# A change to a kernel

A Trainium2 kernel in raw Bass. Each change is traced through the code before it is run; then its result is given, and at the end why.

## The inputs

From the reference program:

~~~python
kernel_name = 'mk_seq_preln_d1_jaxref_r8_be3f04'
_drawn_inputs = setup_inputs
def setup_inputs(seed: int=0):
    np.random.seed(seed)
    _w = jnp.asarray
    def _L0_attn_setup():
        import jax, jax.numpy as jnp
        import numpy as np
        D_INNER, DT_RANK, D_STATE = (256, 64, 16)
        B_SZ, L = (2, 128)
        key = jax.random.key(seed)
        ks = jax.random.split(key, 4)
        x = jax.random.normal(ks[0], (B_SZ, L, D_INNER), dtype=jnp.float32)
        W_xproj = jax.random.normal(ks[1], (DT_RANK + 2 * D_STATE, D_INNER), dtype=jnp.float32) * (1.0 / np.sqrt(D_INNER))
        W_dt = jax.random.normal(ks[2], (D_INNER, DT_RANK), dtype=jnp.float32) * (1.0 / np.sqrt(DT_RANK))
        b_dt = jax.random.normal(ks[3], (D_INNER,), dtype=jnp.float32) * 0.01
        A_log = jnp.log(jnp.broadcast_to(jnp.arange(1, D_STATE + 1, dtype=jnp.float32), (D_INNER, D_STATE)))
        D = jnp.ones((D_INNER,), dtype=jnp.float32)
        return {'x': x, 'W_xproj': W_xproj, 'W_dt': W_dt, 'b_dt': b_dt, 'A_log': A_log, 'D': D}
    _L0_attn_in = _L0_attn_setup()
    def _L0_ffn_setup():
        import jax, jax.numpy as jnp
        import numpy as np
        B, S, D_IN, D_OUT, E = (4, 128, 256, 256, 32)
        MASK_DENSITY = 0.3
        THRESH = 0.5
        key = jax.random.key(seed)
        k_x, k_w, k_m, k_r = jax.random.split(key, 4)
        x = jax.random.normal(k_x, (B, S, D_IN), dtype=jnp.float32)
        bound = np.sqrt(1.0 / D_IN) * np.sqrt(3.0)
        weight = jax.random.uniform(k_w, (D_OUT, D_IN), minval=-bound, maxval=bound, dtype=jnp.float32)
        scale = jnp.ones((D_OUT,), dtype=jnp.float32)
        expert_masks = (jax.random.uniform(k_m, (E, D_OUT, D_IN)) < MASK_DENSITY).astype(jnp.float32)
        router_w = 0.01 * jax.random.normal(k_r, (E, D_IN), dtype=jnp.float32)
        return {'x': x, 'weight': weight, 'scale': scale, 'expert_masks': expert_masks, 'router_w': router_w}
    _L0_ffn_in = _L0_ffn_setup()
    _d = {'L0_attn_x': _L0_attn_in['x'], 'L0_attn_W_xproj': _L0_attn_in['W_xproj'], 'L0_attn_W_dt': _L0_attn_in['W_dt'], 'L0_attn_b_dt': _L0_attn_in['b_dt'], 'L0_attn_A_log': _L0_attn_in['A_log'], 'L0_attn_D': _L0_attn_in['D'], 'L0_ffn_weight': _L0_ffn_in['weight'], 'L0_ffn_scale': _L0_ffn_in['scale'], 'L0_ffn_expert_masks': _L0_ffn_in['expert_masks'], 'L0_ffn_router_w': _L0_ffn_in['router_w']}
    _x0 = _d['L0_attn_x']
    _d['L0_attn_x'] = jax.random.normal(jax.random.fold_in(jax.random.key(seed), 1), (2, 1024, 256), dtype=_x0.dtype)
    del _x0
    return _d
def setup_inputs(seed=0):
    import zlib
    import numpy as np
    out = dict(_drawn_inputs(seed))
    spreads = {'L0_attn_D': (1.0, 0.2), 'L0_ffn_scale': (1.0, 0.2)}
    factors = {'L0_attn_b_dt': 8.0}
    for name, (base, spread) in spreads.items():
        noise = np.random.default_rng([zlib.crc32(name.encode()), seed]).standard_normal(out[name].shape)
        drawn = base * np.exp(spread * noise) if base else spread * noise
        out[name] = jnp.asarray(drawn.astype(out[name].dtype))
    for name, factor in factors.items():
        out[name] = (out[name] * factor).astype(out[name].dtype)
    return out
~~~

## The kernel

This version passes the check below. Parts that the changes do not touch are left out, as marked.

~~~python
import concourse.bass as bass
from concourse import mybir
from contextlib import ExitStack
P = 128
B, L, D = 2, 1024, 256
R, N = 64, 16
E = 32
T = B * L
TB = T // P
LB = L // P
DH = D // P
HC = 512
LH = L // HC
M = 64
TILES = 64
# ... lines 16 to 20 left out
RING = 4
POOL_STATES = (2, 5, 8, 11, 14)
GROUPS = B * DH
TURNS = GROUPS * N
# ... lines 25 to 28 left out
C_ID, C_TRI, C_ONE, C_RE, C_TILE, C_GO, C_TOK, C_END = 0, 128, 256, 384, 416, 480, 992, 1008
def selective_scan_then_routed_ternary_ffn(nc, x, w_xproj, w_dt, b_dt, a_log, d_skip,
                                           weight, scale, masks, router_w, consts, out):
    fp32, fp16, bf16 = mybir.dt.float32, mybir.dt.float16, mybir.dt.bfloat16
    i32 = mybir.dt.int32
    ALU, ACT, AX = mybir.AluOpType, mybir.ActivationFunctionType, mybir.AxisListType
# ... lines 35 to 37 left out
    with ctx:
        def sb(name, shape, dt=fp32):
            return ctx.enter_context(nc.sbuf_tensor(name, shape, dt))
        def sem(name):
            return ctx.enter_context(nc.semaphore(name))
        cst = sb("cst", [P, C_END])
        ident = cst[:, C_ID:C_ID + P]
        ident16 = sb("ident16", [P, P], fp16)
# ... lines 46 to 48 left out
        pick = sb("pick", [96, E], bf16)
# ... lines 50 to 70 left out
        wqT = sb("wqT", [P, DH, D], fp16)
        rw_nat = wqT[:, :, :].rearrange("p h o -> p (h o)").bitcast(fp32)[0:E, :]
        diag_d = sb("diag_d", [P, DH, P])
        bc3 = sb("bc3", [96, T], bf16)
# ... lines 75 to 81 left out
        rstd = sb("rstd", [P, TB])
        shift = sb("shift", [P, TB])
        dA = sb("dA", [P, RING, L])
        xs_sb = sb("xs_sb", [P, 4, 4, ROW])
        h_and_prod = xs_sb[:, :, :, :].rearrange("p s t c -> p (s t c)")
        h = h_and_prod[:, 0:RING * L].rearrange("p (a l) -> p a l", a=RING)
        prod = h_and_prod[:, RING * L:2 * RING * L].rearrange("p (a l) -> p a l", a=RING)
        cb = sb("cb", [P, RING, L])
        route = cb[:, 2:4, :]
        mask_sb = sb("mask_sb", [P, 4, DH, D])
        mask_upper = mask_sb[:, :, :, :].bitcast(bf16).rearrange("p j h (i w) -> p j h i w", w=2)[:, :, :, :, 1]
        wT = sb("wT", [P, E, DH, D], fp16)
        flat = "p a l -> p (a l)"
        before = prod[:, :, :].rearrange(flat)
        wx_nat = before[0:96, 1024:1024 + D]
        wd_nat = before[:, 1536:1536 + DH * R].rearrange("p (h r) -> p h r", h=DH)
        early = wT[:, :, :, :].rearrange("p e h o -> p (e h o)").bitcast(fp32)
        zb = early[:, 0:4 * HC].rearrange("p (q c) -> p q c", q=4)
        soft = early[:, 4 * HC:8 * HC].rearrange("p (q c) -> p q c", q=4)
        bc_rest = early[:, 8 * HC:10 * HC].rearrange("p (c n) -> p c n", c=LH)
        bc_mid = early[:, 10 * HC:11 * HC].bitcast(bf16).rearrange("p (c n) -> p c n", c=LH)
# ... lines 103 to 112 stand in the diff
        y_sb = cb[:, 0:2, :].rearrange("p j (q t d) -> p (j q) t d", t=2, d=D)
        high_low = rows[:, :, 0:D].bitcast(fp16)
        x1 = rows[:, :, SPAN:SPAN + D]
        top_w, token = rows[:, :, SPAN - 2], rows[:, :, SPAN - 1]
        mx = sb("mx", [P, TB])
        se = sb("se", [P, TB])
# ... lines 119 to 127 stand in the diff
        no_token = sb("no_token", [P, 8])
        to_token = sb("to_token", [P, 8], i32)
        zero = wT[:, E - 4:E, :, :].rearrange("p e h o -> p (e h o)").bitcast(fp32)[:, 0:ROW]
        bank = ctx.enter_context(nc.psum_tensor("bank", [P, 8, HC], fp32))
        yacc = bank[:, 0:2, :].rearrange("p c n -> p (c n)")
        b_ps = [bank[:, 4 - 2 * n:6 - 2 * n, :].rearrange("p c n -> p (c n)") for n in range(2)]
        w_ps = bank[:, 7, :]
        r_ps = bank[:, 6, :]
        delta_ps = r_ps
        rw_ps, rw_mid_ps = r_ps[:, 0:DH * E], r_ps[:, DH * E:2 * DH * E]
        mask_ps = w_ps[:, 0:DH * D // 2].bitcast(bf16)
# ... lines 139 to 148 left out
        s_wps = sem("weights_transposed")
        s_wsb = sem("weights_evacuated")
        s_w2 = sem("second_layer_weights_evacuated")
# ... lines 152 to 181 left out
        s_dump = sem("bc_rows_written")
        s_c = [sem(f"c_loaded{j}") for j in range(RING)]
        s_bload = [sem(f"b_loaded{j}") for j in range(2)]
        s_gbx = sem("bx_ready_from_gpsimd")
        s_da = sem("decay_ready")
# ... lines 187 to 196 stand in the diff
        s_shift = sem("shift_ready")
        s_xn2 = sem("xn2_ready")
        s_xn2v = sem("xn2_ready_from_vector")
        s_hi = sem("high_parts_ready")
        s_lo = sem("low_parts_ready")
        s_lov = sem("low_parts_ready_from_vector")
        s_logit = sem("logits_ready")
        s_diff = sem("diff_ready")
        s_diffs = sem("scaled_diff_ready")
        s_tcol = sem("tile_experts_in_a_column")
        s_trow = sem("tile_experts_in_a_row")
        s_ex = sem("exp_ready")
        s_oh = sem("onehot_ready")
        s_inblk = sem("ranks_in_expert_ready")
        s_rank = sem("ranks_ready")
        s_pos = sem("positions_ready")
        s_te = sem("tile_experts_ready")
        s_scat = sem("scattered")
# ... lines 215 to 224 left out
        s_pad = sem("padding_zeroed")
        s_topw = sem("softmax_weights_ready")
        x_v = x.rearrange("b (t p) d -> p b t d", p=P)
        out_v = out.rearrange("b l d -> (b l) d")
        EARLY, LATE = 3, 4
        lanes = slice(R, 96)
        PROMPT = 2
# ... lines 232 to 241 stand in the diff
        masks_done = MASK_FROM + E
        def b_buffer(k):
            half = of_pool[k] % 2
            if k < masks_done:
                return yT[:, 1, half, :]
            return mask_sb[:, 2 * half:2 * half + 2, :, :].rearrange("p j h i -> p (j h i)")
        ROUTER_AT, CENTRE_AT, SIGNS_AT = MASK_FROM, MASK_FROM + 2, MASK_FROM + 4
        LOGITS_AT = {2 * N + 8 + t: t for t in range(LB)}
        HALF_LOGITS_AT = {3 * N + 8 + t: t for t in range(LB)}
# ... lines 251 to 259 left out
        def _(sp):
# ... lines 261 to 267 left out
            def write_bc(b):
                sp.wait_ge(s_low, LH * (b + 1))
                sp.dma_start(bc_rows[b, :, :], xd[lanes, :]).then_inc(s_dump, 16)
            def load_c(k):
                b, n = k // (DH * N), k % N
                if k >= RING:
                    sp.wait_ge(s_prod, k - RING + 1)
                if k % (DH * N) == 0:
                    sp.wait_ge(s_dump, 16 * (b + 1))
                sp.dma_start(cb[:, k % RING, :], bc_rows[b, N + n, :].partition_broadcast(P)).then_inc(s_c[k % RING], 16)
            def load_b(i):
                k = pool_turns[i]
                b, n = k // (DH * N), k % N
                if i >= 2:
                    sp.wait_ge(s_scan, pool_turns[i - 2] + 1)
# ... lines 283 to 290 left out
            if pool_turns:
                sp.wait_ge(s_xnps, 2 * DH * LH)
# ... lines 293 to 295 left out
            if pool_turns:
                load_b(1)
            sp.wait_ge(s_zero, 1)
            for k in range(TURNS):
# ... lines 300 to 306 stand in the diff
                    write_zeros(2 * k + 1)
                if k == N - 4:
                    write_bc(1)
            xs_v = xs.rearrange("(g t p) c -> g p t c", t=4, p=P)
            sp.wait_ge(s_scat, 16 * TB)
# ... lines 312 to 321 left out
        def _(pool):
# ... lines 323 to 325 left out
            pool.tensor_scalar(w_neg[:, :, :], w_nat[:, :, :], -0.25, None, ALU.is_lt).then_inc(s_sign, 1)
            pool.tensor_scalar(w_pos[:, :, :], w_nat[:, :, :], 0.25, None, ALU.is_gt).then_inc(s_sign, 1)
            pool.wait_ge(s_sign, 2)
            pool.tensor_tensor(w_nat[:, :, :], w_pos[:, :, :], w_neg[:, :, :], ALU.subtract).then_inc(s_wq, 1)
            for dh in range(DH):
                pool.tensor_scalar(diag_d[:, dh, :], ident, dsk[:, dh:dh + 1], None, ALU.mult).then_inc(s_diag, 1)
            pool.wait_ge(s_rstd, 2)
            for t in range(POOLED, TB):
                pool.tensor_scalar(xn[:, t, :], x_sb[:, t, :], mv[:, t, 0:1], rstd[:, t:t + 1],
                                   ALU.subtract, ALU.mult).then_inc(s_xnpool, 1)
            def bx(k):
                i, b, dh = of_pool[k], k // (DH * N), k // N % DH
                pool.wait_ge(s_bload[i % 2], 16 * (i // 2 + 1))
                pool.wait_ge(s_u, 2 if k < N else 4 if k < 2 * N else 8)
                pool.tensor_tensor(b_buffer(k), b_buffer(k), u[:, dh, b * L:(b + 1) * L], ALU.mult).then_inc(s_gbx, 1)
            def product(k):
                j = k % RING
                pool.wait_ge(s_c[j], 16 * (k // RING + 1))
                pool.wait_ge(s_scan, k + 1)
                if k >= RING:
                    pool.wait_ge(s_sum, k - 3)
                pool.tensor_tensor(prod[:, j, :], h[:, j, :], cb[:, j, :], ALU.mult).then_inc(s_prod, 1)
            def bc_subtract_high(c):
                pool.wait_ge(s_bchi, c + 1)
                pool.tensor_tensor(bc_rest[lanes, c, :], xd[lanes, c * HC:(c + 1) * HC], bc3[lanes, L + c * HC:L + (c + 1) * HC],
                                   ALU.subtract).then_inc(s_rest, 1)
                pool.wait_ge(s_rest, c + 1)
            def bc_subtract_middle(c):
                pool.wait_ge(s_bcmid, c + 1)
                pool.tensor_tensor(bc_low[lanes, c, :], bc_rest[lanes, c, :], bc_mid[lanes, c, :], ALU.subtract).then_inc(s_bclow, 1)
                pool.wait_ge(s_bclow, c + 1)
# ... lines 357 to 375 stand in the diff
                    pool.wait_ge(s_pos, 1 if t == 0 else 2)
                if t % LB == 0:
                    pool.wait_ge(s_topw, t // LB + 1)
                if t >= LB and t % 4 == 0:
# ... lines 380 to 385 stand in the diff
                    pool.wait_ge(s_fin, q * 2 + (blk + 1))
                    pool.indirect_dma_start(out_v, bass.IndirectOffsetOnAxis(ap=to_token[:, 2 * f + blk:2 * f + blk + 1], axis=0),
                                            y_sb[:, f, blk, :], None, bounds_check=T - 1, oob_is_err=False).then_inc(s_out[f], 16)
            for f in range(4):
                pool.wait_ge(s_out[f], 32 * (QUADS // 4))
        @block.scalar
        def _(act):
            act.dma_start(cst[:, :], consts).then_inc(s_cst, 16)
# ... lines 394 to 399 left out
            def rstd_guess(n, blocks):
# ... lines 401 to 403 left out
                act.activation(r0[:, blocks], lnv[:, blocks], ACT.Exp, scale=-0.5).then_inc(s_r0, 1)
            def xnT_out(b, q, src):
                act.wait_ge(s_xnps, DH * LH * b + q + 1)
                dh, c = q % DH, q // DH
                act.activation(xnT[:, dh, b * L + c * HC:b * L + (c + 1) * HC], src, ACT.Copy).then_inc(s_xnsb, 1)
            def low_out(b, c, src):
                act.wait_ge(s_xd, LH * b + c + 1)
                if b:
                    act.wait_ge(s_z, DH * LH)
                    act.wait_ge(s_bc3, LH)
                    act.wait_ge(s_dump, 16)
                act.activation(xd[:, c * HC:(c + 1) * HC], src[0:96, :], ACT.Copy).then_inc(s_low, 1)
            def soft_part(m, src):
# ... lines 417 to 426 left out
                act.activation(soft[:, m % 4, :], soft[:, m % 4, :], ACT.Exp, scale=-1.0).then_inc(s_exp, 1)
                act.wait_ge(s_exp, m + 1)
                act.activation(soft[:, m % 4, :] if m < 2 else delta_ps, soft[:, m % 4, :], ACT.Ln, bias=1.0).then_inc(s_soft, 1)
            def delta_out(m):
                dh, c = m // 2 % DH, m % 2
                cols = slice(m // 4 * L + c * HC, m // 4 * L + (c + 1) * HC)
# ... lines 433 to 475 left out
            def y_out(g, c=None):
                act.wait_ge(s_sum, N * (g + 1) if c is None else TURNS + c)
                cols = slice(0, L) if c is None else slice(c * HC, (c + 1) * HC)
# ... lines 479 to 482 left out
            for k in range(TURNS):
# ... lines 484 to 502 left out
                if k in (N + 2, N + 3):
                    if k == N + 2:
                        act.wait_ge(s_bcmid, LH)
                        act.wait_ge(s_bclow, LH)
                    for part in range(2):
                        bc_move(k - N - 2, part)
                if k == ROUTER_AT + 1:
                    act.wait_ge(s_wps, 2)
                    act.activation(rwT[:, :, :], rw_ps.rearrange("p (h e) -> p h e", h=DH), ACT.Copy).then_inc(s_w2, 1)
                    act.activation(rw_part[:, :, :], rw_ps.rearrange("p (h e) -> p h e", h=DH), ACT.Copy,
                                   scale=-1.0 / D).then_inc(s_w2, 1)
                if k == CENTRE_AT + 1:
                    act.wait_ge(s_wps, 3)
                    act.activation(rw_mid[:, :, :], rw_mid_ps.rearrange("p (h e) -> p h e", h=DH), ACT.Copy).then_inc(s_w2, 1)
                if k == SIGNS_AT + 1:
                    act.wait_ge(s_wps, 4)
                    act.activation(wqT[:, :, :], r_ps.rearrange("p (h o) -> p h o", h=DH), ACT.Copy).then_inc(s_w2, 1)
            act.activation(ident16[:, :], ident, ACT.Copy).then_inc(s_cast, 1)
            act.activation(tri_bf[:, :], cst[:, C_TRI:C_TRI + P], ACT.Copy).then_inc(s_cast, 1)
            act.activation(ones_bf[:, :], cst[:, C_ONE:C_ONE + P], ACT.Copy).then_inc(s_cast, 1)
            def x1_out(r):
                act.wait_ge(s_yps, r + 1)
                act.activation(x1[:, 2 * r:2 * r + 2, :], bank[:, x1_bank[r], :].rearrange("p (t d) -> p t d", d=D),
                               ACT.Copy).then_inc(s_x1, 1)
            def apply(t):
                act.activation(xn[:, t, :], x1[:, t, :], ACT.Identity, scale=rstd[:, t:t + 1],
                               bias=shift[:, t:t + 1]).then_inc(s_xn2, 1)
            def high_part(q):
                act.activation(high_low[:, 4 * q:4 * q + 4, 0:D], xn[:, 4 * q:4 * q + 4, :], ACT.Copy).then_inc(s_hi, 1)
# ... lines 532 to 538 stand in the diff
            for r in range(4):
                x1_out(r)
# ... lines 541 to 553 stand in the diff
            high_part(1)
            for r in range(4, 8):
                x1_out(r)
# ... lines 557 to 567 stand in the diff
                act.wait_ge(s_tps, q + 1)
                if not head:
                    act.wait_ge(s_mm, q - 1)
                act.activation(xsT_tiles[:, j, :, 0::2, :], bank[:, j, :].bitcast(fp16).rearrange("p (a s t) -> p a s t", s=2, t=M),
                               ACT.Copy).then_inc(s_tsb, 1)
            act.wait_ge(s_pad, 1)
# ... lines 574 to 579 left out
        def _(dve):
            step = [0]
            def then_next(ins):
                step[0] += 1
                ins.then_inc(s_dve, 1)
                dve.wait_ge(s_dve, step[0])
            def norm_stats(blocks, src=x_sb, between=None):
                for t in range(blocks.start, blocks.stop):
                    if x_wait and t % 4 == 0:
                        dve.wait_ge(s_x[t // 4], 16)
                    last = dve.bn_stats(st[:, t, :], src[:, t, :])
# ... lines 591 to 593 left out
                for t in range(blocks.start, blocks.stop):
                    last = dve.bn_aggr(mv[:, t, :], st[:, t, :])
                then_next(last)
                dve.tensor_scalar(ve[:, blocks], mv[:, blocks, 1], EPS, None, ALU.add).then_inc(s_ve, 1)
                if between is not None:
                    between(1)
            def norm_apply(n, blocks, done, src=x_sb, apply=None):
# ... lines 601 to 604 left out
                dve.tensor_tensor(rstd[:, blocks], rr[:, blocks], r0[:, blocks], ALU.mult).then_inc(s_rstd, 1)
                dve.wait_ge(s_rstd, n)
                for t in range(blocks.start, blocks.stop if apply is None else apply):
                    dve.tensor_scalar(xn[:, t, :], src[:, t, :], mv[:, t, 0:1], rstd[:, t:t + 1],
                                      ALU.subtract, ALU.mult).then_inc(done, 1)
            def bc_parts():
                half = [slice(c * HC, (c + 1) * HC) for c in range(LH)]
# ... lines 612 to 633 left out
            def delta_u(m):
                b, dh, c = m // 4, m // 2 % DH, m % 2
                cols = slice(b * L + c * HC, b * L + (c + 1) * HC)
                dve.wait_ge(s_soft, m + 1)
                to = delta[:, dh, cols] if m < 2 else delta_ps
                dve.scalar_tensor_tensor(to, zb[:, m % 4, :], 0.0, soft[:, m % 4, :] if m < 2 else to, ALU.max, ALU.add).then_inc(s_delta, 1)
                dve.wait_ge(s_delta, m + 1)
                dve.tensor_tensor(u[:, dh, cols], to, xnT[:, dh, cols], ALU.mult).then_inc(s_u, 1)
# ... lines 642 to 646 left out
            dve.tensor_tensor(pick[:, :], pick[:, :], ident[0:96, 64:96], ALU.add).then_inc(s_pick, 1)
# ... lines 648 to 651 left out
            dve.tensor_scalar(a_neg[:, :, :], a_exp[:, :, :], -1.0, None, ALU.mult).then_inc(s_a, 1)
# ... lines 653 to 655 left out
            def scan(k):
# ... lines 657 to 660 left out
                else:
                    decays, bx = dA[:, j, :], b_ps[k % 2]
                    dve.wait_ge(s_bready, of_dve[k] + 1)
                    dve.tensor_tensor(bx, bx, u[:, dh, b * L:(b + 1) * L], ALU.mult).then_inc(s_bx, 1)
                    dve.wait_ge(s_bx, of_dve[k] + 1)
                dve.wait_ge(s_da, k + 1)
                if k >= RING:
                    dve.wait_ge(s_prod, k - 3)
                dve.tensor_tensor_scan(h[:, j, :], decays, bx, 0.0, ALU.mult, ALU.add).then_inc(s_scan, 1)
            dve.wait_ge(s_u, 2)
            for k in range(TURNS):
                if k % N == 0 and k:
                    dve.wait_ge(s_u, 4 if k == N else 8)
                scan(k)
                if k in DELTA_AT:
                    delta_u(DELTA_AT[k])
                if k in HIGH_AT:
                    bc_high(HIGH_AT[k])
# ... lines 679 to 684 stand in the diff
                        dve.wait_ge(s_x1, t // 2 + 1)
                    last = dve.bn_stats(st[:, t, :], x1[:, t, :])
                if first == 0:
                    return
                then_next(last)
                for t in range(half * LB, half * LB + LB):
                    last = dve.bn_aggr(mv[:, t, :], st[:, t, :])
                then_next(last)
                blocks = slice(half * LB, half * LB + LB)
                dve.tensor_scalar(ve[:, blocks], mv[:, blocks, 1], EPS, None, ALU.add).then_inc(s_ve, 1)
            def rstd_and_shift(half):
                blocks = slice(half * LB, half * LB + LB)
                dve.wait_ge(s_r0, half + 3)
                then_next(dve.tensor_tensor(rr[:, blocks], r0[:, blocks], r0[:, blocks], ALU.mult))
                then_next(dve.tensor_tensor(rt[:, blocks], rr[:, blocks], ve[:, blocks], ALU.mult))
                then_next(dve.tensor_scalar(rr[:, blocks], rt[:, blocks], -0.5, 1.5, ALU.mult, ALU.add))
                dve.tensor_tensor(rstd[:, blocks], rr[:, blocks], r0[:, blocks], ALU.mult).then_inc(s_rstd, 1)
                dve.wait_ge(s_rstd, half + 3)
                dve.scalar_tensor_tensor(shift[:, blocks], mv[:, blocks, 0], -1.0, rstd[:, blocks],
                                         ALU.mult, ALU.mult).then_inc(s_shift, 1)
# ... lines 705 to 723 stand in the diff
                dve.wait_ge(s_ex, half + 1)
# ... lines 725 to 778 stand in the diff
                dve.wait_ge(s_xs0 if s == 0 and sent is None else s_xs[s // 2], times)
                if sent is not None:
                    dve.wait_ge(s_out[f], sent)
                dve.tensor_scalar(no_token[:, here], rows_of[:, :, SPAN - 1], 0.0, float(SKIP), ALU.is_equal, ALU.mult).then_inc(s_none, 1)
                dve.wait_ge(s_mm, q + 1)
                dve.tensor_tensor(y_sb[:, f, :, :], bank[:, 2 + f, :].rearrange("p (t d) -> p t d", t=2),
                                  scale_bc[:, :].unsqueeze(1).to_broadcast([P, 2, D]), ALU.mult).then_inc(s_ysb, 1)
                dve.wait_ge(s_none, q + 1)
                dve.scalar_tensor_tensor(to_token[:, here], no_token[:, here], -1.0, rows_of[:, :, SPAN - 1],
                                         ALU.add, ALU.add).then_inc(s_to, 1)
                dve.wait_ge(s_ysb, q + 1)
                dve.wait_ge(s_to, q + 1)
                for blk in range(2):
                    dve.scalar_tensor_tensor(y_sb[:, f, blk, :], y_sb[:, f, blk, :], rows_of[:, blk, SPAN - 2:SPAN - 1],
                                             rows_of[:, blk, SPAN:SPAN + D], ALU.mult, ALU.add).then_inc(s_fin, 1)
# ... lines 794 to 799 left out
        def _(pe):
# ... lines 801 to 805 left out
            for dh in range(DH):
                mm = pe.transpose(wd_ps[:, dh * P:(dh + 1) * P], wd_nat[:, dh, :], ident)
            mm.then_inc(s_wps, 1)
            def turn_xn(b, q, dst):
                dh, c = q % DH, q // DH
                for t in range(4):
# ... lines 812 to 816 left out
                    mm = pe.transpose(dst[:, t * P:(t + 1) * P], xn[:, blk, dh * P:(dh + 1) * P], ident)
                mm.then_inc(s_xnps, 1)
            def project(b, c, dst):
                cols = slice(b * L + c * HC, b * L + (c + 1) * HC)
                pe.wait_ge(s_xnsb, DH * LH * b + DH * (c + 1))
                for dh in range(DH):
                    mm = pe.matmul(dst[0:96, :], wxT[:, dh, :], xnT[:, dh, cols], start=(dh == 0), stop=(dh == DH - 1))
# ... lines 824 to 836 left out
            def prepare(k):
                if k in SOFT_AT:
                    m = SOFT_AT[k]
                    pe.wait_ge(s_abs, m)
                    pe.wait_ge(s_low, LH if m < 4 else B * LH)
                    delta_in(m, w_ps)
                if k in PROJECT_AT:
                    c = PROJECT_AT[k]
                    pe.wait_ge(s_abs, 4)
                    pe.wait_ge(s_low, LH + c)
# ... lines 847 to 850 left out
            def b_rows(k):
                b, n = k // (DH * N), k % N
                if k >= 2:
                    pe.wait_ge(s_scan, k - 1)
                for c in range(LH):
                    cols = slice(b * L + c * HC, b * L + (c + 1) * HC)
                    mm = pe.matmul(b_ps[k % 2][:, c * HC:(c + 1) * HC], pick[:, n:n + 1].to_broadcast([96, P]),
                                   bc3[:, cols], start=True, stop=True)
                mm.then_inc(s_bready, 1)
            def turn_signs(dst):
                for ic in range(DH):
                    for oc in range(DH):
                        mm = pe.transpose(dst[:, ic * D + oc * P:ic * D + (oc + 1) * P],
                                          w_nat[:, oc, ic * P:(ic + 1) * P], ident)
                mm.then_inc(s_wps, 1)
            def turn_mask(e, j, times):
                pe.wait_ge(s_mask[j], times)
                pe.wait_ge(s_wt, e)
                for ic in range(DH):
                    for oc in range(DH):
                        mm = pe.transpose(mask_ps[:, ic * D + oc * P:ic * D + (oc + 1) * P],
                                          mask_upper[:, j, oc, ic * P:(ic + 1) * P], ident_bf[:, :])
                mm.then_inc(s_mps, 1)
            def skip_and_residual(g, t):
                b, dh = g // DH, g % DH
                cols = yacc[:, t * P:(t + 1) * P]
                pe.matmul(cols, diag_d[:, dh, :], xnT[:, dh, b * L + t * P:b * L + (t + 1) * P],
                          start=False, stop=False, skip_group_check=True)
# ... lines 879 to 886 stand in the diff
                        mm.then_inc(s_sum, 1)
                mm.then_inc(s_sum, 1)
            for q in range(DH):
                turn_xn(1, q, bank[:, xn_bank[q], :])
            pe.wait_ge(s_abs, 2)
            for q in range(DH, DH * LH):
                turn_xn(1, q, bank[:, xn_bank[q], :])
            pe.wait_ge(s_bc3, LH)
            pe.wait_ge(s_low, LH)
            b_rows(0)
            pe.wait_ge(s_xnsb, DH * LH + 3)
# ... lines 898 to 905 stand in the diff
                    b_rows(k + 1)
                if k >= N and n == LAG:
                    pe.wait_ge(s_yT, g)
                if k >= LAG:
                    sums(k - LAG, (k - LAG) % RING, first=(n == LAG), last=(n == LAG - 1))
                if RING <= n < RING + LB:
                    skip_and_residual(g, n - RING)
                if k == 1:
                    pe.wait_ge(s_xnsb, 2 * DH * LH)
                prepare(k)
                if k == ROUTER_AT:
                    pe.wait_ge(s_dsb, B * DH * LH - 2)
                    pe.wait_ge(s_u, B * DH * LH)
                    for dh in range(DH):
                        mm = pe.transpose(rw_ps[:, E * dh:E * dh + E], rw_nat[:, dh * P:(dh + 1) * P], ident[0:E, 0:E])
                    mm.then_inc(s_wps, 1)
                if k == CENTRE_AT:
                    pe.wait_ge(s_w2, 2)
                    for dh in range(DH):
# ... lines 925 to 927 left out
                        mm = pe.matmul(here, cst[:, C_ONE:C_ONE + P], rw_part[:, 1, :], start=False, stop=True)
                    mm.then_inc(s_wps, 1)
                if k == SIGNS_AT:
                    pe.wait_ge(s_w2, 3)
                    pe.wait_ge(s_wq, 1)
                    turn_signs(r_ps)
                if k in LOGITS_AT:
                    pe.wait_ge(s_w2, 4)
                    for dh in range(DH):
                        mm = logits(0, LOGITS_AT[k], dh, first=(dh == 0))
                    if LOGITS_AT[k] == LB - 1:
                        mm.then_inc(s_logit, 1)
                if k in HALF_LOGITS_AT:
                    pe.wait_ge(s_wt, E)
                    pe.wait_ge(s_yT, GROUPS - 1)
                    logits(1, HALF_LOGITS_AT[k], 0, first=(HALF_LOGITS_AT[k] == 0))
                if 0 <= k - MASK_FROM < E:
                    turn_mask(k - MASK_FROM, k % 4, 16 * ((k - MASK_FROM) // 4 + 1))
            def turn_x1(r):
                for t in range(2):
                    for dh in range(DH):
                        blk = 2 * r + t
# ... lines 950 to 963 stand in the diff
                for t in range(4 * c, 4 * c + 4):
                    mm = logits(1, t, 1, first=False)
            mm.then_inc(s_logit, 1)
# ... lines 967 to 973 stand in the diff
            pe.wait_ge(s_oh, 2)
            pe.wait_ge(s_cast, 3)
            oh_f = oh[:, :, :].rearrange("p t e -> p (t e)")
# ... lines 977 to 986 stand in the diff
                if not head:
                    pe.wait_ge(s_tsb, q - 1)
                tps = bank[:, j, :].bitcast(fp16)
                parts = xs_sb[:, s // 2, 2 * (s % 2):2 * (s % 2) + 2, 0:D].bitcast(fp16)
                for blk in range(2):
                    for part in range(4):
                        at = (4 * blk + part) * P
                        mm = pe.transpose(tps[:, at:at + P], parts[:, blk, part * P:(part + 1) * P], ident16[:, :])
                mm.then_inc(s_tps, 1)
            def experts_of(q):
                _, experts = nc.values_load_multi_w_load_instructions(
                    te[0:1, bass.ds(q * 4, 4)], engines=[mybir.EngineType.PE], min_val=0, max_val=E - 1,
                    skip_runtime_bounds_check_because="VectorE takes the minimum with E - 1, and a count is not negative")
                return experts
            def multiply(q, f, experts, head=False):
# ... lines 1002 to 1004 left out
                for tile in range(4):
                    blk, odd = tile // 2, tile % 2
                    for part in range(4):
                        mm = pe.matmul(bank[:, 2 + f, blk * D:(blk + 1) * D],
                                       xsT[:, f % 2, blk, part, odd * M:odd * M + P],
                                       wT[:, bass.ds(experts[tile], 1), part % 2, :].rearrange("p e o -> p (e o)"),
# ... lines 1011 to 1017 stand in the diff
                    multiply(s - 1, (s - 1) % 4, experts[(s - 1) % 2], head=(s < 5))
                    experts[(s - 1) % 2] = experts_of(s + 1)
            with pe.Fori(1, QUADS // 8) as i:
                for s in range(8):
# ... lines 1022 to 1026 left out
def _constants():
# ... lines 1028 to 1031 left out
    c[:, C_ONE:C_ONE + P] = 1.0
    c[:, C_RE:C_RE + E] = E - np.arange(E)
    c[:, C_TILE:C_TILE + TILES] = np.arange(TILES)
    c[:, C_GO:C_GO + E * TB] = np.arange(E * TB) % TB > 0
    c[:, C_TOK:C_TOK + TB] = 1 + np.arange(P)[:, None] + P * np.arange(TB)
# ... lines 1037 to 1052 left out
~~~

## The check

Each version is built for the chip and then run in the instruction-level simulator with its race detector on. The run must end, and the outputs must be finite and agree with the reference within bounds. A version can fail by a data race, a semaphore race, a deadlock, NaN or inf, wrong values, a read of memory that it has not written, or a refusal by the build. The simulator fills memory that was never written with NaN and refuses most reads of bytes that still belong to an earlier tile.

## Change 1, to the kernel above

~~~diff
--- before.py
+++ after.py
@@ -103,10 +103,9 @@
         bc_low = early[:, 11 * HC:12 * HC].bitcast(bf16).rearrange("p (c n) -> p c n", c=LH)
         w_neg, w_pos = (early[:, n * HC:(n + 1) * HC].rearrange("p (h i) -> p h i", h=DH) for n in range(12, 14))
         after = dA[:, :, :].rearrange(flat)
-        diff, ex, cand, where = (after[:, n * TB * E:(n + 1) * TB * E].rearrange("p (t e) -> p t e", t=TB)
-                                 for n in range(4))
-        upto = cand.rearrange("p t e -> p (t e)")
-        past = after[0:TILES, 4 * TB * E:4 * TB * E + E]
+        ex = after[:, 0:TB * E].rearrange("p (t e) -> p t e", t=TB)
+        upto = after[:, 2 * TB * E:3 * TB * E]
+        past = after[0:TILES, TB * E:TB * E + E]
         xsT = xn[:, :, :].rearrange("p t d -> p (t d)")[:, 0:2 * 2 * 4 * 3 * M // 2].bitcast(fp16).rearrange(
             "p (j b q t) -> p j b q t", j=2, b=2, q=4)
         xsT_tiles = xsT.rearrange("p j b q (s t) -> p j (b q) s t", t=M)
@@ -119,9 +118,7 @@
         spare = route[:, 1, L // 2:L]
         first = sb("first", [P, TB])
         oh = spare[:, 0:TB * E // 2].bitcast(bf16).rearrange("p (t e) -> p t e", t=TB)
-        cnt, cnt_t, ntile, incl, base = (spare[:, TB * E // 2 + n * E:TB * E // 2 + (n + 1) * E] for n in range(5))
-        cnt, cnt_t = cnt.bitcast(i32), cnt_t.bitcast(i32)
-        pos_f = sb("pos_f", [P, TB])
+        incl, base = (spare[:, TB * E // 2 + n * E:TB * E // 2 + (n + 1) * E] for n in range(2))
         pos = sb("pos", [P, TB], i32)
         te_f = route[0:TILES, 0, L // 2:L // 2 + 1]
         te = sb("te", [1, TILES], i32)
@@ -187,10 +184,13 @@
         s_bx = sem("bx_ready")
         s_scan = sem("scan_done")
         s_prod = sem("product_ready")
+        s_last = sem("last_product_halves_ready")
+        s_crow = sem("last_c_row_ready")
         s_sum = sem("product_summed")
         s_mps = sem("mask_transposed")
         s_wt = sem("mask_evacuated")
         s_wm = sem("expert_weights_ready")
+        s_wmp = sem("expert_weights_ready_from_gpsimd")
         s_yT = sem("yT_ready")
         s_yps = sem("y_transposed")
         s_x1 = sem("x1_ready")
@@ -232,10 +232,15 @@
         LAG = 3
         POOLED = TB - 4
         Q4 = TB // 4
-        x1_bank = (4, 5, 2, 3, 5, 2, 3, 0)
+        x1_bank = (2, 3, 4, 5, 5, 2, 3, 0)
         logit_bank = (6, 7)
-        upto_bank, rank_bank, te_bank = 6, 4, 7
+        upto_bank, rank_bank, te_bank = 6, 4, 5
         sign_ps = bank[:, 1, :]
+        diff, cand = ([bank[:, logit_bank[half], n * LB * E:(n + 1) * LB * E].rearrange("p (t e) -> p t e", e=E)
+                       for half in range(B)] for n in range(2))
+        where = bank[:, rank_bank, :].rearrange("p (t e) -> p t e", e=E)
+        cnt, ntile = (bank[:, logit_bank[1], LB * E + n * E:LB * E + (n + 1) * E].bitcast(i32) for n in range(2))
+        pos_f = bank[:, logit_bank[1], LB * E + 2 * E:LB * E + 2 * E + TB]
         pool_turns = [k for k in range(TURNS) if k % N in POOL_STATES]
         of_pool = [sum(1 for p in pool_turns if p < k) for k in range(TURNS + 1)]
         of_dve = [k - of_pool[k] for k in range(TURNS + 1)]
@@ -300,7 +305,7 @@
                 for i in range(2, len(pool_turns)):
                     if k == max(pool_turns[i - 2], masks_done - 2 + 2 * (i % 2) if pool_turns[i] >= masks_done else 0):
                         load_b(i)
-                if k + RING < TURNS:
+                if k + RING < TURNS - 1:
                     load_c(k + RING)
                 if k < N:
                     write_zeros(2 * k)
@@ -357,19 +362,24 @@
             for k in range(TURNS):
                 if k + 2 in pool_turns:
                     bx(k + 2)
-                product(k)
+                if k < TURNS - 1:
+                    product(k)
                 if k in HIGH_AT or k in MIDDLE_AT:
                     pool.wait_ge(s_prod, k + 1)
                 if k in HIGH_AT:
                     bc_subtract_high(HIGH_AT[k])
                 if k in MIDDLE_AT:
                     bc_subtract_middle(MIDDLE_AT[k])
+            pool.wait_ge(s_wt, E)
+            pool.wait_ge(s_w2, 4)
+            mine = wT[:, E - 8:E, :, :].rearrange("p e h o -> p e (h o)")
+            pool.tensor_tensor(mine, mine, wqT[:, :, :].rearrange("p h o -> p (h o)").unsqueeze(1).to_broadcast([P, 8, DH * D]),
+                               ALU.mult).then_inc(s_wmp, 1)
             for q in range(Q4 // 2):
                 pool.wait_ge(s_hi, q + 1)
                 pool.tensor_tensor(high_low[:, 4 * q:4 * q + 4, D:2 * D], xn[:, 4 * q:4 * q + 4, :],
                                    high_low[:, 4 * q:4 * q + 4, 0:D], ALU.subtract).then_inc(s_lo, 1)
             pool.wait_ge(s_lo, Q4 // 2)
-            pool.memset(xsT_tiles[:, :, :, 1, :].rearrange("p j a t -> p (j a) t"), 0.0).then_inc(s_pad, 1)
             pool.wait_ge(s_zeroed, 16 * BLOCKS)
             for t in range(TB):
                 if t == 0 or t == PROMPT:
@@ -380,6 +390,7 @@
                     pool.wait_ge(s_lov, t // 4 - Q4 // 2 + 1)
                 pool.indirect_dma_start(xs, bass.IndirectOffsetOnAxis(ap=pos[:, t:t + 1], axis=0),
                                         rows[:, t, :], None).then_inc(s_scat, 16)
+            pool.memset(xsT_tiles[:, :, :, 1, :].rearrange("p j a t -> p (j a) t"), 0.0).then_inc(s_pad, 1)
             for q in range(QUADS):
                 f = q % 4
                 for blk in range(2):
@@ -532,7 +543,7 @@
             def exp_of(half):
                 t = slice(half * LB, (half + 1) * LB)
                 act.wait_ge(s_diffs, half + 1)
-                act.activation(ex[:, t, :], diff[:, t, :], ACT.Exp).then_inc(s_ex, 1)
+                act.activation(ex[:, t, :], ex[:, t, :], ACT.Exp).then_inc(s_ex, 1)
             act.wait_ge(s_bx, of_dve[TURNS])
             if pool_turns:
                 act.wait_ge(s_gbx, len(pool_turns))
@@ -541,13 +552,13 @@
             for c in range(LH):
                 y_out(GROUPS - 1, c)
             rstd_guess(3, slice(0, LB))
+            exp_of(0)
             act.wait_ge(s_shift, 1)
             act.wait_ge(s_logit, 1)
             for t in range(4):
                 apply(t)
             act.wait_ge(s_xn2, 4)
             high_part(0)
-            exp_of(0)
             for t in range(4, 8):
                 apply(t)
             act.wait_ge(s_xn2, 8)
@@ -557,11 +568,15 @@
             rstd_guess(4, slice(LB, TB))
             act.wait_ge(s_shift, 2)
             act.wait_ge(s_logit, 2)
-            for t in range(8, 12):
+            for t in (8, 9):
+                apply(t)
+            act.wait_ge(s_xn2, 10)
+            act.wait_ge(s_xn2v, 2)
+            high_part(2)
+            exp_of(1)
+            for t in (14, 15):
                 apply(t)
             act.wait_ge(s_xn2, 12)
-            high_part(2)
-            exp_of(1)
             act.wait_ge(s_xn2v, 4)
             high_part(3)
             def quad_out(q, j, head=False):
@@ -679,6 +694,14 @@
                 if k in MIDDLE_AT:
                     bc_middle(MIDDLE_AT[k])
             x_wait = False
+            last = TURNS - 1
+            dve.wait_ge(s_crow, 1)
+            dve.wait_ge(s_scan, TURNS)
+            dve.wait_ge(s_sum, last - 3)
+            for c in range(LH):
+                cols = slice(c * HC, (c + 1) * HC)
+                dve.tensor_tensor(prod[:, last % RING, cols], h[:, last % RING, cols], b_ps[(last + 1) % 2][:, cols],
+                                  ALU.mult).then_inc(s_last, 1)
             def stats(half, first):
                 for t in range(half * LB + first * 4, half * LB + first * 4 + 4):
                     if t % 2 == 0:
@@ -705,19 +728,18 @@
             from_end = cst[:, C_RE:C_RE + E].unsqueeze(1).to_broadcast([P, LB, E])
             def largest(half):
                 t = slice(half * LB, (half + 1) * LB)
-                logits = bank[:, logit_bank[half], 0:LB * E].rearrange("p (t e) -> p t e", e=E)
                 dve.wait_ge(s_logit, half + 1)
-                then_next(dve.tensor_reduce(mx[:, t], logits, AX.X, ALU.max))
-                dve.tensor_tensor(diff[:, t, :], logits, mx[:, t].unsqueeze(2).to_broadcast([P, LB, E]), ALU.subtract).then_inc(s_diff, 1)
+                then_next(dve.tensor_reduce(mx[:, t], diff[half], AX.X, ALU.max))
+                dve.tensor_tensor(diff[half], diff[half], mx[:, t].unsqueeze(2).to_broadcast([P, LB, E]), ALU.subtract).then_inc(s_diff, 1)
             def one_hot(half):
                 t = slice(half * LB, (half + 1) * LB)
                 dve.wait_ge(s_diff, half + 1)
-                then_next(dve.scalar_tensor_tensor(cand[:, t, :], diff[:, t, :], 0.0, from_end, ALU.is_equal, ALU.mult))
-                then_next(dve.tensor_reduce(first[:, t], cand[:, t, :], AX.X, ALU.max))
-                dve.tensor_tensor(oh[:, t, :], from_end, first[:, t].unsqueeze(2).to_broadcast([P, LB, E]), ALU.is_equal).then_inc(s_oh, 1)
+                then_next(dve.scalar_tensor_tensor(cand[half], diff[half], 0.0, from_end, ALU.is_equal, ALU.mult))
+                then_next(dve.tensor_reduce(first[:, t], cand[half], AX.X, ALU.max))
+                dve.tensor_tensor(oh[:, t, :], cand[half], first[:, t].unsqueeze(2).to_broadcast([P, LB, E]), ALU.is_equal).then_inc(s_oh, 1)
             def scaled(half):
                 t = slice(half * LB, (half + 1) * LB)
-                dve.tensor_tensor(diff[:, t, :], diff[:, t, :], rstd[:, t].unsqueeze(2).to_broadcast([P, LB, E]),
+                dve.tensor_tensor(ex[:, t, :], diff[half], rstd[:, t].unsqueeze(2).to_broadcast([P, LB, E]),
                                   ALU.mult).then_inc(s_diffs, 1)
             def weights(half):
                 t = slice(half * LB, (half + 1) * LB)
@@ -725,54 +747,51 @@
                 then_next(dve.tensor_reduce(se[:, t], ex[:, t, :], AX.X, ALU.add))
                 dve.reciprocal(top_w[:, t], se[:, t])
                 dve.tensor_copy(token[:, t], cst[:, C_TOK + half * LB:C_TOK + (half + 1) * LB]).then_inc(s_topw, 1)
+            largest(0)
+            one_hot(0)
             stats(0, 0)
             stats(0, 1)
-            largest(0)
             rstd_and_shift(0)
-            one_hot(0)
+            scaled(0)
             largest(1)
             one_hot(1)
-            scaled(0)
             weights(0)
             dve.wait_ge(s_rank, 1)
-            then_next(dve.tensor_tensor_scan(upto[:, :], cst[:, C_GO:C_GO + E * TB], bank[:, upto_bank, :], 0.0, ALU.mult, ALU.add))
-            then_next(dve.tensor_scalar(cnt[:, :], upto[:, TB - 1::TB], float(M - 1), None, ALU.add))
-            dve.tensor_tensor(where[:, :, :], bank[:, rank_bank, :].rearrange("p (t e) -> p t e", e=E),
-                              upto[:, :].rearrange("p (e t) -> p t e", e=E), ALU.add).then_inc(s_inblk, 1)
-            then_next(dve.tensor_scalar(cnt_t[:, :], cnt[:, :], M.bit_length() - 1, None, ALU.arith_shift_right))
-            then_next(dve.tensor_copy(ntile[:, :], cnt_t[:, :]))
-            then_next(dve.tensor_tensor_scan(incl[:, :], cst[:, C_ONE:C_ONE + E], ntile[:, :], 0.0, ALU.mult, ALU.add))
-            then_next(dve.tensor_tensor(base[:, :], incl[:, :], ntile[:, :], ALU.subtract))
-            dve.wait_ge(s_inblk, 1)
+            then_next(dve.tensor_tensor_scan(upto, cst[:, C_GO:C_GO + E * TB], bank[:, upto_bank, :], 0.0, ALU.mult, ALU.add))
+            then_next(dve.tensor_scalar(cnt, upto[:, TB - 1::TB], float(M - 1), None, ALU.add))
+            then_next(dve.tensor_scalar(ntile, cnt, M.bit_length() - 1, None, ALU.arith_shift_right))
+            then_next(dve.tensor_tensor_scan(incl, cst[:, C_ONE:C_ONE + E], ntile, 0.0, ALU.mult, ALU.add))
+            then_next(dve.tensor_tensor(base, incl, ntile, ALU.subtract))
             for t in (slice(0, PROMPT), slice(PROMPT, TB)):
-                then_next(dve.scalar_tensor_tensor(where[:, t, :], base[:, :].unsqueeze(1).to_broadcast([P, t.stop - t.start, E]),
+                then_next(dve.tensor_tensor(where[:, t, :], where[:, t, :], upto.rearrange("p (e t) -> p t e", e=E)[:, t, :], ALU.add))
+                then_next(dve.scalar_tensor_tensor(where[:, t, :], base.unsqueeze(1).to_broadcast([P, t.stop - t.start, E]),
                                                    float(M), where[:, t, :], ALU.mult, ALU.add))
                 then_next(dve.tensor_tensor(where[:, t, :], where[:, t, :], oh[:, t, :], ALU.mult))
                 then_next(dve.tensor_reduce(pos_f[:, t], where[:, t, :], AX.X, ALU.add))
                 dve.tensor_copy(pos[:, t], pos_f[:, t]).then_inc(s_pos, 1)
-            then_next(dve.tensor_scalar(past, incl[0:TILES, :], cst[0:TILES, C_TOK:C_TOK + 1], None, ALU.is_lt))
-            dve.tensor_reduce(te_f, past, AX.X, ALU.add).then_inc(s_tcol, 1)
             stats(1, 0)
             stats(1, 1)
-            dve.wait_ge(s_trow, 1)
-            dve.tensor_scalar(te[:, :], bank[0:1, te_bank, 0:TILES], float(E - 1), None, ALU.min).then_inc(s_te, 1)
             rstd_and_shift(1)
-            scaled(1)
-            for t in range(TB - 4, TB):
+            for t in range(LB + 2, LB + 6):
                 dve.tensor_scalar(xn[:, t, :], x1[:, t, :], mv[:, t, 0:1], rstd[:, t:t + 1],
                                   ALU.subtract, ALU.mult).then_inc(s_xn2v, 1)
-            weights(1)
+            scaled(1)
             for q in range(Q4 // 2, Q4):
                 dve.wait_ge(s_hi, q + 1)
                 dve.tensor_tensor(high_low[:, 4 * q:4 * q + 4, D:2 * D], xn[:, 4 * q:4 * q + 4, :],
                                   high_low[:, 4 * q:4 * q + 4, 0:D], ALU.subtract).then_inc(s_lov, 1)
+                if q == Q4 // 2:
+                    weights(1)
+            then_next(dve.tensor_scalar(past, incl[0:TILES, :], cst[0:TILES, C_TOK:C_TOK + 1], None, ALU.is_lt))
+            dve.tensor_reduce(te_f, past, AX.X, ALU.add).then_inc(s_tcol, 1)
+            dve.wait_ge(s_trow, 1)
+            dve.tensor_scalar(te[:, :], bank[0:1, te_bank, 0:TILES], float(E - 1), None, ALU.min).then_inc(s_te, 1)
             dve.wait_ge(s_wt, E)
             dve.wait_ge(s_w2, 4)
             dve.wait_ge(s_wps, 5)
-            for e in range(0, E, 8):
+            for e in range(0, E - 8, 8):
                 eight = wT[:, e:e + 8, :, :].rearrange("p e h o -> p e (h o)")
-                signs = sign_ps if e < E // 2 else wqT[:, :, :].rearrange("p h o -> p (h o)")
-                dve.tensor_tensor(eight, eight, signs.unsqueeze(1).to_broadcast([P, 8, DH * D]), ALU.mult).then_inc(s_wm, 1)
+                dve.tensor_tensor(eight, eight, sign_ps.unsqueeze(1).to_broadcast([P, 8, DH * D]), ALU.mult).then_inc(s_wm, 1)
             def finish(q, s, times, sent=None):
                 f, rows_of = s % 4, xs_sb[:, s // 2, 2 * (s % 2):2 * (s % 2) + 2, :]
                 here = slice(2 * f, 2 * f + 2)
@@ -879,8 +898,11 @@
                 pe.matmul(cols, x_sb[:, b * LB + t, dh * P:(dh + 1) * P], ident,
                           start=False, stop=False, skip_group_check=True)
             def sums(k, j, first=False, last=False, apart=False):
-                pe.wait_ge(s_prod, k + 1)
+                if k < TURNS - 1:
+                    pe.wait_ge(s_prod, k + 1)
                 for c in range(LH):
+                    if k == TURNS - 1:
+                        pe.wait_ge(s_last, c + 1)
                     mm = pe.matmul(yacc[:, c * HC:(c + 1) * HC], ident, prod[:, j, c * HC:(c + 1) * HC],
                                    start=first, stop=last, skip_group_check=True)
                     if apart and c == 0:
@@ -898,8 +920,18 @@
             def logits(half, t, dh, first):
                 return pe.matmul(bank[:, logit_bank[half], t * E:(t + 1) * E], yT[:, half, dh, t * P:(t + 1) * P],
                                  rw_mid[:, dh, :], start=first, stop=(dh == DH - 1), skip_group_check=True)
+            def last_c_row():
+                k = TURNS - 1
+                pe.wait_ge(s_scan, k)
+                for c in range(LH):
+                    cols = slice(L + c * HC, L + (c + 1) * HC)
+                    mm = pe.matmul(b_ps[(k + 1) % 2][:, c * HC:(c + 1) * HC], pick[:, N + k % N:N + k % N + 1].to_broadcast([96, P]),
+                                   bc3[:, cols], start=True, stop=True)
+                mm.then_inc(s_crow, 1)
             for k in range(TURNS):
                 g, n = k // N, k % N
+                if k == TURNS - 1:
+                    last_c_row()
                 if k + 1 == 2 * N:
                     pe.wait_ge(s_bc3, LH + 4)
                 if k + 1 < TURNS and k + 1 not in pool_turns:
@@ -950,14 +982,14 @@
                         mm = pe.transpose(bank[:, x1_bank[r], t * D + dh * P:t * D + (dh + 1) * P],
                                           yT[:, blk // LB, dh, (blk % LB) * P:(blk % LB + 1) * P], ident)
                 mm.then_inc(s_yps, 1)
-            for k in range(TURNS - LAG, TURNS - 1):
-                sums(k, k % RING)
-            pe.wait_ge(s_scan, TURNS - 1)
+            sums(TURNS - 3, (TURNS - 3) % RING)
+            pe.wait_ge(s_scan, TURNS)
             turn_x1(0)
             turn_x1(1)
-            pe.wait_ge(s_scan, TURNS)
+            pe.wait_ge(s_last, LH)
             turn_x1(2)
             turn_x1(3)
+            sums(TURNS - 2, (TURNS - 2) % RING)
             sums(TURNS - 1, (TURNS - 1) % RING, last=True, apart=True)
             for c in range(LH):
                 pe.wait_ge(s_yT, GROUPS + c)
@@ -967,7 +999,6 @@
             pe.wait_ge(s_x1, 4)
             for r in range(4, 8):
                 turn_x1(r)
-            turn_signs(sign_ps)
             def keep_clock(n, dst):
                 for _ in range(n):
                     pe.matmul(dst, ident16[:, :], wT[:, 0, :, :].rearrange("p h o -> p (h o)"), start=True, stop=True)
@@ -977,10 +1008,15 @@
             pe.matmul(bank[:, upto_bank, :].rearrange("p (e t) -> p e t", e=E), ones_bf[:, :], oh[:, :, :].rearrange("p t e -> p e t"),
                       start=True, stop=True)
             pe.matmul(bank[:, rank_bank, :], tri_bf[:, :], oh_f, start=True, stop=True).then_inc(s_rank, 1)
+            turn_signs(sign_ps)
+            pe.wait_ge(s_x1, 8)
             pe.wait_ge(s_tcol, 1)
             pe.matmul(bank[0:1, te_bank, 0:TILES], te_f, ident[0:TILES, 0:TILES], start=True, stop=True).then_inc(s_trow, 1)
             pe.wait_ge(s_te, 1)
-            pe.wait_ge(s_wm, E // 8)
+            pe.wait_ge(s_scat, 16 * TB)
+            keep_clock(8, bank[:, 5, :])
+            pe.wait_ge(s_wm, E // 8 - 1)
+            pe.wait_ge(s_wmp, 1)
             def turn(q, s, times, head=False):
                 j = s % 2
                 pe.wait_ge(s_xs0 if s == 0 and head else s_xs[s // 2], times)
@@ -1011,7 +1047,6 @@
                                        start=(odd == 0 and part == 0), stop=(odd == 1 and part == 3))
                 mm.then_inc(s_mm, 1)
             experts = [experts_of(q) for q in range(2)]
-            keep_clock(14, bank[:, 5, :])
             for s in range(8):
                 turn(s, s, 16, head=(s < 2))
                 if s:
~~~

### Trace

1. The hunks, in order.
- 103: `diff`, `cand`, `where` leave `dA`; `ex` is floats 0..511, `past` 512..543, `upto` 1024..1535.
- 119: `cnt`, `ntile`, `pos_f` leave SBUF; `incl`, `base` stay in `spare`.
- 187: new `s_last`, `s_crow`, `s_wmp`.
- 232: `x1_bank` becomes (2,3,4,5,5,2,3,0), `te_bank` 5; `diff`/`cand` in banks 6 and 7, `where` bank 4, `cnt`, `ntile` (i32) and `pos_f` in bank 7, columns 256..335.
- 300, 357: no `load_c(63)`, no `product(63)`; GpSimd multiplies `wT[24:32]` by `wqT`.
- 357, 380: the `xsT_tiles` memset moves behind the scatters.
- 532 to 557: `exp_of` works in place, `exp_of(0)` moves up; ScalarE applies blocks 8, 9, 14, 15.
- 679: VectorE forms product 63 from `b_ps[0]`.
- 705, 725: routing works on PSUM and is reordered; blocks 10..13 on VectorE; three `s_wm` increments.
- 879, 898: `sums` waits on `s_last`; new `last_c_row`.
- 950 to 1011: TensorE tail reordered; `turn_signs` and `keep_clock` move.

2. Last turn. `last_c_row` waits `s_scan` 63, so scan 62, the last reader of `b_ps[0]` (banks 4, 5), is finished; state 15 is not a pool state, so scan 63 uses `b_ps[1]` (banks 2, 3). It reads `pick[:, 31]`, inside [96, 32]. The `pick` add takes `ident[0:96, 64:96]`, which reaches row 95; how `pick` and `bc3` are filled is left out. VectorE waits `s_crow`, `s_scan` 64 and `s_sum` 60. `sums(60)` comes in trip 63, after `last_c_row`, and `s_sum` 60 needs only `sums(59)`, the previous reader of `prod` slot 3. `h` slot 3 is scan 63's output. `s_prod` tops out at 63; the largest waits are `sums(62)` at 63, scan 63 at 60 and `load_c(62)` at 59. All can be met.

3. Banks for `turn_x1`. r=0,1 write banks 2, 3 after `s_scan` 64; r=2,3 write banks 4, 5 after `s_last` 2. r=4..7 write 5, 2, 3, 0 after `s_x1` 4. Bank 0 is `yacc` half 0, read by `y_out(3, 0)`, and TensorE has already waited `s_yT` 4 and 5. `s_sum` reaches 63 after `sums(62)`, then 64 and 65 with `apart`, matching `TURNS + c`. ScalarE reads banks 2..5 and 0 while VectorE routes in banks 6, 7. The rank matmul into bank 4 follows `s_x1` 4. `where` in bank 4 meets no ScalarE access, since r=4..7 avoid it.

4. Does `upto_bank` 6 overwrite a live `diff[0]`? The matmul waits `s_oh` 2, raised by `one_hot(1)`. On VectorE `scaled(0)`, the last reader of `diff[0]`, now precedes `largest(1)`. That queue is strict FIFO and `s_oh` fires on completion of the later op, behind several `then_next` waits; bank 6 is free.

5. Bank 7 layout. `diff[1]` is columns 0..255, `cand[1]` 256..511. `cnt` 256..287, `ntile` 288..319 and `pos_f` 320..335 overlay `cand[1]`, whose last read is the `oh` op; `cnt` is written after `s_rank` 1, which follows `s_oh` 2. `diff[1]` survives for `scaled(1)`. TensorE next touches bank 7 in no printed line, and `te_bank` has left it. Writes to bank 7 by VectorE follow `s_logit` 2, so the half-1 accumulation is closed. All new PSUM writes are 4-byte dtypes.

6. Operand legality. The Trainium skill, PSUM — Partial Sum Buffer, allows VectorE one PSUM tensor input. Product 63: `b_ps` only. `largest`: `diff` plus SBUF `mx`. `oh`: `cand` plus `first`. `where` ops pair with `upto`, `base`, `oh`, all SBUF. `incl` scan: `cst` plus `ntile`; `base`: `incl` plus `ntile`. `ntile` is now i32 into a scan and a subtract; the Trainium skill, VectorE: DVE Perf Modes, says integer operands are converted and exact below 2^24, and counts stay at most 32. Whether the builder accepts an i32 scan input is not printed. The GpSimd multiply is SBUF only.

7. Values. `cand` equals `E - e` where `diff` is 0, else 0; `first` is at least 1, so `cand == first` marks one expert, as before. `where` gains `upto` per slice, then `base*M`: the same sum. Signs: experts 0..23 from `sign_ps`, 24..31 from `wqT`, each once.

8. Same-engine reads after writes. `scaled(0)` reads `rstd` after the `s_rstd` 3 wait and `diff[0]` after `s_diff` 1. `scaled(1)` likewise with 4 and 2. `exp_of` waits `s_diffs`, `weights` waits `s_ex`. `ex` overwrites `dA` slot 0 after VectorE's wait on `s_scan` 64. `pos_f` in the second slice is disjoint from the first copy.

9. Deadlock? ScalarE: `x1_out` 0..3, `y_out`, `rstd_guess(3)`, `exp_of(0)`. VectorE reaches `scaled(0)` after `s_logit` 1 (trip 47), `s_x1` 4 and `s_r0` 3, all raised earlier on ScalarE. `s_shift` 1 precedes `s_diffs` 1. Half 1: `high_part(2)` needs blocks 8..11: `s_xn2` 10 gives 8, 9, `s_xn2v` 2 gives 10, 11. `high_part(3)`: `s_xn2` 12 gives 14, 15, `s_xn2v` 4 gives 12, 13. `weights(1)` waits `exp_of(1)`, which needs `scaled(1)`, issued earlier. The scatters need `s_pos`, `s_topw` 2, `s_lov` 2, none depending on `s_te`. TensorE: `s_rank`, `turn_signs` (`s_wps` 5), `s_tcol`, `s_trow`, `s_te`, `s_scat`, `s_wm` 3. No cycle.

10. Bank 5. `x1_out(4)` reads it; `pe.wait_ge(s_x1, 8)` guards the `te` matmul. `keep_clock(8)` overwrites it after `s_te`. It reads `wT[:, 0, :, :]` before `pe.wait_ge(s_wm, E // 8 - 1)`. Previously it ran after the `s_wm` wait. VectorE, after raising `s_te`, waits `s_wt`, `s_w2`, `s_wps` 5 and writes `wT[:, 0:8]` in place. TensorE's waits before `keep_clock` are `s_te` 1 and `s_scat` 256. `s_scat` derives from `s_pos`, `s_topw`, `s_lov`, all raised by VectorE before `s_te`, so it carries no knowledge of the `s_wm` ops. Conversely VectorE's `s_wps` 5 comes from `turn_signs`, which precedes `keep_clock`. A TensorE read and a VectorE write of `wT[:, 0]` therefore have no order either way.

11. GpSimd `wT[24:32]` multiply. `zero` aliases `wT[28:32]`; the evacuations counted by `s_wt` 32 overwrite it first, and their guard against `write_zeros` is left out. Consumers wait `s_wmp` 1. This op precedes step 10 in time but shows no printed fault.

12. Moved memset. It overwrites `xn` floats 0..1535 (blocks 0..5). Readers are `high_part` and the low subtractions; GpSimd has waited `s_lo` 2 and `s_lov` 2 by then. ScalarE waits `s_pad` before `quad_out`, and nothing GpSimd needs earlier depends on it.

13. Weighing. Steps 2 to 9, 11 and 12 close on printed waits; a build refusal of the i32 PSUM operands is possible but unsupported by any printed line. The unordered pair of step 10 exists on every schedule: the result of `keep_clock` is unused, so values would be right, but the race detector is expected to report the read of `wT[:, 0]` against the in-place VectorE multiply.

Verdict before the run: it fails with a data race (chance of passing: 10 in 100).

### Result

The version failed with a data race.

~~~text
RaceCondition: Single-core race (core 0)
READ(wT) without proper synchronization with prior op WRITE(wT) which is DVE instruction #287, but this READ is only synchronized with DVE instructions through #286.
Prior Instruction I-1917 : DVE TensorTensor wait:S[weights_transposed]>=5 out=[dt.float16@wT_set:[[16384, 128], [1, 4096]]] in=[dt.float16@wT_set:[[16384, 128], [1, 4096]], dt.float32@bank_set+512:[[4096, 128], [0, 8], [1, 512]]] op=AluOpType.mult  update:S[expert_weights_ready]++1
Current Instruction I-2934 :  PE Matmult wait:S[scattered]>=256 out=[dt.float32@bank_set+2560:[[4096, 128], [1, 512]]] in=[dt.float16@wT_set:[[16384, 128], [1, 512]], dt.float16@ident16_set:[[128, 128], [1, 128]]] start_tensor_calc=True stop_tensor_calc=True tile_size=(128, 128) tile_position=(0, 0) 
~~~

## Trying a fix

Step 10 found it: the message's matmul, waiting `s_scat` 256 and writing bank 5, is `keep_clock`; I-1917 is the first in-place multiply by `sign_ps`. Reading `wqT`, final after `s_w2` 4, removes the shared bytes and keeps `keep_clock` early; a wait would move it.

~~~diff
--- before.py
+++ after.py
@@ -1002,5 +1002,5 @@
             def keep_clock(n, dst):
                 for _ in range(n):
-                    pe.matmul(dst, ident16[:, :], wT[:, 0, :, :].rearrange("p h o -> p (h o)"), start=True, stop=True)
+                    pe.matmul(dst, ident16[:, :], wqT[:, :, :].rearrange("p h o -> p (h o)"), start=True, stop=True)
             pe.wait_ge(s_oh, 2)
             pe.wait_ge(s_cast, 3)
~~~

`wqT` has the same fp16 [128, 512] shape. TensorE has waited `s_w2` 4 in the logits branch, after ScalarE's last printed write; GpSimd only reads it, so no write meets the read. The bank 5 output still follows `s_x1` 8 and `s_te` 1. The remaining risk is a later fault, after the last scatter, that this race hid, or a left-out writer of `wqT`; neither is visible, so passing is likely. Chance of passing: 88 in 100.

The patched version passed the check.

The run confirms that this read was the fault and that no further one shows in the simulator; the patched version was not run on a chip. The patch cures it: the dummy matmul no longer reads bytes being rewritten, no wait is added, and `keep_clock(8, bank[:, 5, :])` stays ahead of the `s_wm` wait. It gives up nothing that the change set out to do. No other printed call of `keep_clock` needs mending.

## Why change 1 failed

The deciding rule comes from the Trainium skill, Trainium Architecture — The Big Picture: engines are ordered only through semaphores. In the passing kernel `pe.wait_ge(s_wm, E // 8)` preceded `keep_clock(14, bank[:, 5, :])`, so every in-place multiply of `wT` was finished first.

By the code only the checker objects: `keep_clock` merely reads `wT`, no printed line reads its output, and `multiply` later overwrites bank 5 with `start` set (chip not run).

The trace in hindsight. The forecast before the run was right, and step 10 decided it.

Step 9 is false in "all raised earlier on ScalarE": TensorE raises `s_logit`.

Step 12 overstates the memset in "It overwrites `xn` floats 0..1535": that range is all of `xsT`, and `xsT_tiles[:, :, :, 1, :]` is only the middle one of every three 64-element tiles, 512 of the 1536 floats. These still fall in blocks 0..5, so the step's conclusion stands.

The build accepted the i32 PSUM operands doubted in steps 6 and 13, and the patched version keeps them. Step 2 (filling of `pick` and `bc3`) and step 11 (the guard against `write_zeros`) rested on left-out lines, so step 13 is false in "Steps 2 to 9, 11 and 12 close on printed waits". The patched version keeps that code, which settles both for the simulator only.

To carry over. When an instruction is moved ahead of a semaphore wait, check every access on another engine that the wait ordered against it; a dummy matmul that only keeps TensorE warm is no exception. An unused result does not exempt the read from the race check, so each write of its operand must be ordered either before the read or after it.
